# A change to a kernel

A Trainium2 kernel in Tile. Each change is traced through the code before it is run; then its result is given, and at the end why.

## The inputs

The reference program's inputs, by name, type and shape:

~~~text
x: float32 [4, 192, 128, 128]
L0_conv_w_qkv: float32 [768, 192, 1, 1]
L0_conv_w_dw: float32 [768, 1, 3, 3]
L0_conv_w_proj: float32 [192, 192, 1, 1]
L0_conv_w_fc1: float32 [12, 192, 1, 1]
L0_conv_b_fc1: float32 [12]
L0_conv_w_fc2: float32 [192, 12, 1, 1]
L0_conv_b_fc2: float32 [192]
L0_conv_temperature: float32 [8, 1, 1]
L1_conv_pos_w: float32 [192, 1, 3, 3]
L1_conv_pos_b: float32 [192]
L1_conv_qkv_w: float32 [576, 192]
L1_conv_proj_w: float32 [192, 192]
~~~

## The kernel

This version passes the check below. Lines that stand in the diff are not repeated here, as marked.

~~~python
from contextlib import ExitStack
import concourse.bass as bass
import concourse.tile as tile
from concourse import mybir
from concourse._compat import with_exitstack
F32 = mybir.dt.float32
BF16 = mybir.dt.bfloat16
AF = mybir.ActivationFunctionType
ALU = mybir.AluOpType
AX = mybir.AxisListType
B, C, H, W = 4, 192, 128, 128
HEADS0 = 8
CH0 = C // HEADS0
RED = 12
NPX = H * W
HALF = 96
G = 64
NG = 3
RB = 4
NB = H // RB
PX = RB * W
RING = 12
NT = 9
HD1 = 32
NS = NG * NT * 4
GT = NT * 4
QR = 28
def segments(row, n=RB):
    out, done = [], 0
    while done < n:
        slot = (row + done) % RING
        length = min(n - done, RING - slot)
# ... lines 33 to 50 stand in the diff
            nc.vector.scalar_tensor_tensor(
                out[:, o : o + n, :],
                ring[:, slot : slot + n, dx : dx + W],
                w[:, t : t + 1],
                out[:, o : o + n, :],
                ALU.mult,
                ALU.add,
            )
def rows3(t):
    return t.rearrange("p (r w) -> p r w", w=W)
@with_exitstack
def channel_attention_then_dilated_attention(ctx: ExitStack, tc: tile.TileContext, d, out: bass.AP):
# ... lines 63 to 142 stand in the diff
                    if i == NB - 1:
                        nc.vector.tensor_reduce(xrow[:, :, 0:1], xt[:, :, PX - W : PX], AX.X, ALU.add)
                if i == 0:
                    continue
# ... lines 147 to 270 stand in the diff
        rings = ctx.enter_context(tc.tile_pool(name="p2r", bufs=1))
        xp = ctx.enter_context(tc.tile_pool(name="p2x", bufs=3))
        w4 = ctx.enter_context(tc.tile_pool(name="p2a", bufs=4))
        w3 = ctx.enter_context(tc.tile_pool(name="p2b", bufs=3))
        w2 = ctx.enter_context(tc.tile_pool(name="p2c", bufs=2))
        w1 = ctx.enter_context(tc.tile_pool(name="p2d", bufs=1))
# ... lines 277 to 330 stand in the diff
                    mm3(pc, wp, m, xt, stop=False)
                    mm3(pc, mix, m, vs, start=False)
                    nc.scalar.activation(
                        hring[:, m, slot : slot + RB, 1 : W + 1], rows3(pc), AF.Identity, bias=bias[:, m : m + 1]
                    )
                if i == NB - 1:
                    nc.gpsimd.memset(hring[:, :, H % RING, :], 0.0)
            def position(i):
                ys = []
                for g in range(NG):
                    y = w4.tile([128, PX], F32, tag="y", name=f"y{p}_{i}_{g}")
                    dwconv_taps(
                        nc,
                        rows3(y),
                        hring[:, g],
                        posw[:, g, :],
                        i * RB,
                        lambda o, a, g=g: nc.scalar.activation(
                            o, a, AF.Identity, bias=posb[:, g : g + 1], scale=posw[:, g, 4:5]
                        ),
                    )
                    ys.append(y)
                return ys
            def qkv(i, ys):
                slot = i * RB % RING
                q = w2.tile([128, NG, PX], F32, tag="q", name=f"q{p}_{i}")
                qs[i] = q
                for g in range(NG):
                    pad = g + 1
                    for which, ring in ((0, None), (1, kring), (2, vring)):
                        pc = ps_c.tile([128, PX], F32, tag="pc", name=f"pq{p}_{i}_{g}_{which}")
                        mm3(pc, wqkv, which * NG + g, ys)
                        if ring is None:
                            nc.scalar.copy(q[:, g, :], pc)
                            continue
                        rows = ring[:, g, slot : slot + RB, :]
                        nc.scalar.copy(rows[:, :, 3 : 3 + W], rows3(pc))
                        nc.gpsimd.tensor_copy(rows[:, :, 3 - pad : 3], rows[:, :, 3 + pad : 3 : -1])
                        nc.gpsimd.tensor_copy(
                            rows[:, :, 3 + W : 3 + W + pad], rows[:, :, W + 1 : W + 1 - pad : -1]
                        )
                        cols = slice(3 - pad, 3 + W + pad)
                        if i == 0:
                            for r in range(1, pad + 1):
                                nc.gpsimd.tensor_copy(ring[:, g, RING - r, cols], ring[:, g, r, cols])
            def reflect_below():
                for g in range(NG):
                    pad = g + 1
                    cols = slice(3 - pad, 3 + W + pad)
                    for ring in (kring, vring):
                        for r in range(1, pad + 1):
                            nc.gpsimd.tensor_copy(
                                ring[:, g, (H - 1 + r) % RING, cols], ring[:, g, (H - 1 - r) % RING, cols]
                            )
            def windows(ring, i, g, t):
                dil = g + 1
                dy, dx = (t // 3 - 1) * dil, (t % 3 - 1) * dil
                for slot, n, o in segments(i * RB + dy):
                    yield ring[:, g, slot : slot + n, 3 + dx : 3 + dx + W], slice(o * W, (o + n) * W)
            def scores(i):
                q = qs.pop(i)
                sc = ps_s.tile([128, PX], F32, tag="sc", name=f"sc{p}_{i}")
                for n in range(NG * NT):
                    g, t = divmod(n, NT)
                    row, quad = divmod(n, 4)
                    prod = w3.tile([128, PX], F32, tag="prod", name=f"prod{p}_{i}_{n}")
                    for win, px in windows(kring, i, g, t):
                        nc.vector.tensor_mul(rows3(prod[:, px]), rows3(q[:, g, px]), win)
                    nc.tensor.matmul(
                        sc[quad * 32 : (quad + 1) * 32, :],
                        pick[:, QR - 4 * row : QR - 4 * row + 32],
                        prod,
                        start=row == 0,
                        stop=n + 4 >= NG * NT,
                    )
                s_sb = w1.tile([128, PX], F32, tag="s_sb", name=f"s{p}_{i}")
                nc.scalar.copy(s_sb, sc)
                return s_sb
            def softmax(i, s_sb):
                st = ps_s.tile([128, RB, NS], F32, tag="st", name=f"st{p}_{i}")
                for r in range(RB):
                    nc.tensor.matmul(st[:, r, :], s_sb[:, r * W : (r + 1) * W], order, start=True, stop=True)
                nh = RB * NG
                e = w2.tile([128, RB, NS], F32, tag="e", name=f"e{p}_{i}")
                mx = w2.tile([128, nh, 4], F32, tag="mx", name=f"mx{p}_{i}")
                sm = w2.tile([128, nh, 4], F32, tag="sm", name=f"sm{p}_{i}")
                by_tap = lambda a: a.rearrange("p r (g t f) -> p (r g) t f", t=NT, f=4)
                over = lambda a: a.rearrange("p r (g t f) -> p (r g) f t", t=NT, f=4)
                wide = lambda a: a.unsqueeze(2).to_broadcast([128, nh, NT, 4])
                nc.vector.tensor_reduce(mx, over(st), AX.X, ALU.max)
                nc.vector.tensor_sub(by_tap(e), by_tap(st), wide(mx))
                nc.scalar.activation(e, e, AF.Exp, scale=HD1**-0.5)
                nc.vector.reduce_sum(sm, over(e), axis=AX.X)
                nc.vector.reciprocal(sm, sm)
                nc.vector.tensor_mul(by_tap(e), by_tap(e), wide(sm))
                parts = w2.tile([128, RB, NG, 3, GT], BF16, tag="parts", name=f"parts{p}_{i}")
                part = lambda s: parts[:, :, :, s, :].rearrange("p r g c -> p (r g) c")
                whole = e.rearrange("p r (g c) -> p (r g) c", c=GT)
                nc.scalar.copy(part(0), whole)
                nc.vector.tensor_sub(whole, whole, part(0))
                nc.scalar.copy(part(1), whole)
                nc.vector.tensor_sub(part(2), whole, part(1))
                return parts
            def weights(i, parts):
                tr = []
                for g in range(NG):
                    pe = ps_s.tile([128, PX], BF16, tag="pe", name=f"pe{p}_{i}_{g}")
                    for r in range(RB):
                        nc.tensor.transpose(
                            pe[:NS, r * W : (r + 1) * W], parts[:, r, g].rearrange("p s c -> p (s c)"), ident16
                        )
                    e_sb = w1.tile([NS, PX], BF16, tag=f"e_sb{g}", name=f"e_sb{p}_{i}_{g}")
                    nc.scalar.copy(e_sb, pe[:NS, :])
                    tr.append(e_sb)
                return tr
            def mixed(i, e_sb):
                accs = []
                for g in range(NG):
                    acc = w4.tile([128, PX], F32, tag="acc", name=f"acc{p}_{i}_{g}")
                    for t in range(NT):
                        n = g * NT + t
                        ex = ps_e.tile([128, PX], F32, tag="ex", name=f"ex{p}_{i}_{n}")
                        nc.tensor.matmul(ex, spread[:, t, :], e_sb[g], start=True, stop=True)
                        term = acc
                        if t:
                            term = w3.tile([128, PX], F32, tag="term", name=f"term{p}_{i}_{n}")
                        for win, px in windows(vring, i, g, t):
                            nc.vector.tensor_mul(rows3(term[:, px]), rows3(ex[:, px]), win)
                        if t:
                            nc.gpsimd.tensor_add(acc, acc, term)
                    accs.append(acc)
                for m in range(NG):
                    pc = ps_c.tile([128, PX], F32, tag="pc", name=f"po{p}_{i}_{m}")
                    mm3(pc, wo, m, accs)
                    o = w3.tile([128, PX], F32, tag="o", name=f"o{p}_{i}_{m}")
                    nc.scalar.copy(o, pc)
                    for im in range(2):
                        nc.sync.dma_start(
                            out[2 * p + im, m * G : (m + 1) * G, i * RB : (i + 1) * RB, :].rearrange(
                                "c h w -> c (h w)"
# ... lines 471 to 480 stand in the diff
                    s_sb = scores(a)
                    e = softmax(a, s_sb)
                if 0 <= i - 1 < NB:
                    layer0(i - 1)
                if a >= 0:
                    e_sb = weights(a, e)
                ys = position(i - 2) if 0 <= i - 2 < NB else None
                if a >= 0:
                    mixed(a, e_sb)
                if ys is not None:
                    qkv(i - 2, ys)
# ... lines 492 to 498 stand in the diff
    order = np.zeros((128, NS), f)
    for col in range(NS):
        order[col // 4 % 4 * 32 + col // 16 * 4 + col % 4, col] = 1
    spread = np.zeros((3, NT, 4, NT, 4, HD1), f)
    for t in range(NT):
        for h in range(4):
            spread[:, t, h, t, h] = 1
# ... lines 506 to 513 stand in the diff
        "spread": spread.reshape(NS, NT, 128).astype(bf),
        "ident16": np.eye(128, dtype=f).astype(bf),
    }
def _laid_out(inputs):
    import numpy as np
    a = {k: np.asarray(v) for k, v in inputs.items()}
    wq = a["L0_conv_w_qkv"][:, :, 0, 0]
    dw = a["L0_conv_w_dw"][:, 0].reshape(4 * C, NT)
    wproj = a["L0_conv_w_proj"][:, :, 0, 0]
    w1 = a["L1_conv_qkv_w"]
    def halves(w):
        return w.reshape(2, HALF, -1).transpose(1, 0, 2)
    def twice(w):
        g = w.reshape(NG, G, -1).transpose(1, 0, 2)
        return np.concatenate([g, g])
    def pair(w):
        m = w.shape[0] // G
        t = w.reshape(m, G, NG, G).transpose(3, 2, 0, 1)
        z = np.zeros((2, G, NG, m, 2, G), w.dtype)
# ... lines 533 to 552 stand in the diff
        "wqkv": pair(w1),
        "wo": pair(a["L1_conv_proj_w"]),
        **_shapes_only(),
    }
    return {k: np.ascontiguousarray(v) for k, v in out.items()}
def build(arrays):
    import concourse.bacc as bacc
    nc = bacc.Bacc("TRN2", target_bir_lowering=False, num_devices=1)
    d = {
        n: nc.dram_tensor(f"in_{n}", a.shape, mybir.dt.from_np(a.dtype), kind="ExternalInput").ap()
        for n, a in arrays.items()
    }
    out = nc.dram_tensor("out_0", (B, C, H, W), F32, kind="ExternalOutput").ap()
    with tile.TileContext(nc) as tc:
        channel_attention_then_dilated_attention(tc, d, out)
    return nc
def kernel(**inputs):
    from concourse.bass_utils import run_bass_kernel_spmd
    arrays = _laid_out(inputs)
    nc = build(arrays)
    r = run_bass_kernel_spmd(nc, [{f"in_{n}": v for n, v in arrays.items()}], core_ids=[0])
    return r.results[0]["out_0"]
~~~

## The check

Each version is built for the chip and then run in the instruction-level simulator with its race detector on. The run must end, and the outputs must be finite and agree with the reference within bounds. A version can fail by a data race, a semaphore race, a deadlock, NaN or inf, wrong values, a read of memory that it has not written, or a refusal by the build. The simulator fills memory that was never written with NaN and refuses most reads of bytes that still belong to an earlier tile. Tile gives a tile its slot at its first write; tiles of one tag take their slots in the order in which the code first writes them, while other ready work may be reordered; a deadlock over slots is found when the kernel is built. The race detector takes semaphore waits and drains, with what follows from them, as order. Queue order serves between TensorE's matmuls and transposes, except in the row-tile case below; on another engine it does not order a compute instruction's write after an earlier compute instruction's read, whatever the distance. It also counts as data races, when nothing orders them, two engines on one PSUM bank and 32-partition quadrant, reads included; two matmuls from different row tiles of one tiling mode into one bank and quadrant; and two Pool instructions in which different Q7 cores both read or both write the same 16 partitions, the cores being counted from each operand's start partition. A wait on an engine's compute instruction covers its earlier compute instructions. Most reads of SBUF or PSUM bytes last written under another tensor's name are refused, padding included.

## Change 1, to the kernel above

~~~diff
--- before.py
+++ after.py
@@ -33,18 +33,11 @@
         out.append((slot, length, done))
         done += length
     return out
-def dwconv_taps(nc, out, ring, w, row, start, side=None):
+def dwconv_taps(nc, out, ring, w, row, start):
     slot = row % RING
     start(out, ring[:, slot : slot + RB, 1 : W + 1])
-    done = [4]
-    if side is not None:
-        for t in (3, 5):
-            term = rows3(side())
-            nc.scalar.activation(term, ring[:, slot : slot + RB, t - 3 : t - 3 + W], AF.Copy, scale=w[:, t : t + 1])
-            nc.gpsimd.tensor_add(out, out, term)
-            done.append(t)
     for t in range(NT):
-        if t in done:
+        if t == 4:
             continue
         dy, dx = t // 3 - 1, t % 3
         for slot, n, o in segments(row + dy):
@@ -63,80 +56,100 @@
     nc = tc.nc
     x = d["x"]
     const = ctx.enter_context(tc.tile_pool(name="const", bufs=1))
-    dram = ctx.enter_context(tc.tile_pool(name="dram", bufs=2, space=bass.MemoryType.DRAM))
+    dram = ctx.enter_context(tc.tile_pool(name="dram", bufs=1, space=bass.MemoryType.DRAM))
     def load(pool, name):
         t = pool.tile(list(d[name].shape), d[name].dtype, tag=name, name=name)
         nc.sync.dma_start(t, d[name])
         return t
-    ident = load(const, "ident")
     mixes, biases = [], []
     for p in range(B // 2):
         mix = const.tile([128, NG, NG, 128], F32, tag=f"mix{p}", name=f"mix{p}")
         nc.gpsimd.memset(mix, 0.0)
         mixes.append(mix)
         biases.append(const.tile([128, NG], F32, tag=f"bias{p}", name=f"bias{p}"))
-    first_pass(tc, d, x, load, dram, ident, mixes, biases)
-    second_pass(tc, d, x, load, ident, mixes, biases, out)
-def first_pass(tc, d, x, load, dram, ident, mixes, biases):
+    qk_dram = dram.tile([B, 2 * C, H, W], F32, tag="qk_dram", name="qk_dram")
+    v_dram = dram.tile([B, C, H, W], F32, tag="v_dram", name="v_dram")
+    mix_dram = dram.tile([B, C, C], F32, tag="mix_dram", name="mix_dram")
+    project(tc, d, x, load, qk_dram, v_dram, biases)
+    channel_attention(tc, d, load, qk_dram, mix_dram, mixes)
+    second_pass(tc, d, x, load, mixes, biases, v_dram, out)
+def project(tc, d, x, load, qk_dram, v_dram, biases):
     nc = tc.nc
     with ExitStack() as ctx:
         wts = ctx.enter_context(tc.tile_pool(name="p1w", bufs=1))
         rings = ctx.enter_context(tc.tile_pool(name="p1r", bufs=1))
         xs_p = ctx.enter_context(tc.tile_pool(name="p1x", bufs=4))
-        qk_p = ctx.enter_context(tc.tile_pool(name="p1q", bufs=6))
-        tr_p = ctx.enter_context(tc.tile_pool(name="p1t", bufs=6))
+        u_p = ctx.enter_context(tc.tile_pool(name="p1u", bufs=4))
+        v_p = ctx.enter_context(tc.tile_pool(name="p1v", bufs=6))
         junk_p = ctx.enter_context(tc.tile_pool(name="p1j", bufs=2))
-        side_p = ctx.enter_context(tc.tile_pool(name="p1z", bufs=6))
         st = ctx.enter_context(tc.tile_pool(name="p1s", bufs=2))
-        ps_u = ctx.enter_context(tc.tile_pool(name="p1pu", bufs=3, space=bass.MemoryType.PSUM))
-        ps_t = ctx.enter_context(tc.tile_pool(name="p1pt", bufs=3, space=bass.MemoryType.PSUM))
+        ps_u = ctx.enter_context(tc.tile_pool(name="p1pu", bufs=6, space=bass.MemoryType.PSUM))
         ps_g = ctx.enter_context(tc.tile_pool(name="p1pg", bufs=2, space=bass.MemoryType.PSUM))
-        wqk, dwqk = load(wts, "wqk"), load(wts, "dwqk")
-        wl, dwl = load(wts, "wl"), load(wts, "dwl")
-        wprojT, wprojI = load(wts, "wprojT"), load(wts, "eye")
+        wx, wx2, dwv = load(wts, "wx"), load(wts, "wx2"), load(wts, "dwv")
+        wl, wl2, dwl = load(wts, "wl"), load(wts, "wl2"), load(wts, "dwl")
+        wprojI, wprojT = load(wts, "eye"), load(wts, "wprojT")
         fc1T, bfc1, fc2T, bfc2 = (load(wts, n) for n in ("fc1T", "bfc1", "fc2T", "bfc2"))
-        tempr, mask = load(wts, "tempr"), load(wts, "mask")
         nc.vector.tensor_add(wprojI, wprojI, wprojT)
         ring = rings.tile([128, 3, RING, W + 2], F32, tag="ring", name="ring")
         nc.gpsimd.memset(ring, 0.0)
-        attn = rings.tile([HALF, 2, C], F32, tag="attn", name="attn")
-        nc.gpsimd.memset(attn, 0.0)
-        def first_tap(mt):
-            def start(o, i):
-                nc.scalar.activation(o, i, AF.Copy, scale=dwqk[:, mt, 4:5])
-            return start
-        def side():
-            return side_p.tile([128, PX], F32, tag="side", name="side")
-        for b in range(B):
-            gram = st.tile([HALF, 2, HALF], F32, tag="gram", name=f"gram{b}")
-            ssq = st.tile([128, 3, NB], F32, tag="ssq", name=f"ssq{b}")
-            xsum = st.tile([HALF, 2, NB], F32, tag="xsum", name=f"xsum{b}")
-            xcol = st.tile([HALF, 2, 2, H], F32, tag="xcol", name=f"xcol{b}")
-            xrow = st.tile([HALF, 2, 3], F32, tag="xrow", name=f"xrow{b}")
-            nc.gpsimd.memset(gram, 0.0)
+        for p in range(B // 2):
+            im0 = 2 * p
+            xsum = st.tile([128, 3, NB], F32, tag="xsum", name=f"xsum{p}")
+            xcol = st.tile([128, 3, 2, H], F32, tag="xcol", name=f"xcol{p}")
+            xrow = st.tile([128, 3, 3], F32, tag="xrow", name=f"xrow{p}")
             nc.gpsimd.memset(xrow, 0.0)
-            if b:
+            if p:
                 nc.gpsimd.memset(ring[:, :, RING - 1, :], 0.0)
             for i in range(NB + 1):
                 if i < NB:
-                    xt = xs_p.tile([HALF, 2, PX], F32, tag="xt", name=f"xt{b}_{i}")
+                    rows = slice(i * RB, (i + 1) * RB)
+                    xt = xs_p.tile([128, 3, PX], F32, tag="xt", name=f"xt{p}_{i}")
                     nc.sync.dma_start(
-                        xt, x[b, :, i * RB : (i + 1) * RB, :].rearrange("(s p) h w -> p s (h w)", p=HALF)
-                    )
+                        xt[:, 0:2, :], x[im0 : im0 + 2, 0:128, rows, :].rearrange("b c h w -> c b (h w)")
+                    )
+                    for im in range(2):
+                        nc.sync.dma_start(
+                            xt[im * G : (im + 1) * G, 2, :], x[im0 + im, 128:C, rows, :].rearrange("c h w -> c (h w)")
+                        )
                     slot = i * RB % RING
+                    us = [u_p.tile([128, 3, PX], F32, tag="us", name=f"us{p}_{i}_{im}") for im in range(2)]
                     for mt in range(3):
-                        pu = ps_u.tile([128, PX], F32, tag="pu", name=f"pu{b}_{i}_{mt}")
-                        for s in range(2):
-                            nc.tensor.matmul(
-                                pu, wqk[:, s, mt * 128 : (mt + 1) * 128], xt[:, s, :], start=s == 0, stop=s == 1
-                            )
-                        nc.scalar.copy(ring[:, mt, slot : slot + RB, 1 : W + 1], rows3(pu))
-                    for s in range(2):
-                        junk = junk_p.tile([128, PX], F32, tag="junk", name=f"jx{b}_{i}_{s}")
-                        nc.scalar.activation(junk[:HALF], xt[:, s, :], AF.Copy, accum_out=xsum[:, s, i : i + 1])
+                        cols = slice(mt * 128, (mt + 1) * 128)
+                        pus = [ps_u.tile([128, PX], F32, tag="pu", name=f"pu{p}_{i}_{mt}_{im}") for im in range(2)]
+                        for im in range(2):
+                            nc.tensor.matmul(pus[im], wx[:, cols], xt[:, im, :], start=True, stop=False)
+                        for im in range(2):
+                            half = slice(im * G, (im + 1) * G)
+                            nc.tensor.matmul(pus[im], wx2[half, cols], xt[half, 2, :], start=False, stop=True)
+                        for im in range(2):
+                            nc.scalar.copy(us[im][:, mt, :], pus[im])
+                    for im in range(2):
+                        nc.sync.dma_start(
+                            qk_dram[im0 + im, :, rows, :].rearrange("(m c) h w -> c m (h w)", c=128), us[im]
+                        )
+                    pus = [ps_u.tile([128, PX], F32, tag="pu", name=f"pv{p}_{i}_{im}") for im in range(3)]
+                    for im in range(2):
+                        nc.tensor.matmul(pus[im], wx[:, 2 * C : 2 * C + 128], xt[:, im, :], start=True, stop=False)
+                    for im in range(2):
+                        half = slice(im * G, (im + 1) * G)
+                        nc.tensor.matmul(
+                            pus[im], wx2[half, 2 * C : 2 * C + 128], xt[half, 2, :], start=False, stop=True
+                        )
+                    for im in range(2):
+                        half = slice(im * G, (im + 1) * G)
+                        nc.tensor.matmul(pus[2][half], wx[:, 2 * C + 128 :], xt[:, im, :], start=True, stop=False)
+                    for im in range(2):
+                        half = slice(im * G, (im + 1) * G)
+                        nc.tensor.matmul(
+                            pus[2][half], wx2[half, 2 * C + 128 :], xt[half, 2, :], start=False, stop=True
+                        )
+                    for k in range(3):
+                        nc.scalar.copy(ring[:, k, slot : slot + RB, 1 : W + 1], rows3(pus[k]))
+                    for k in range(3):
+                        junk = junk_p.tile([128, PX], F32, tag="junk", name=f"jx{p}_{i}_{k}")
+                        nc.scalar.activation(junk, xt[:, k, :], AF.Copy, accum_out=xsum[:, k, i : i + 1])
                         nc.gpsimd.tensor_copy(
-                            xcol[:, s, :, i * RB : (i + 1) * RB].rearrange("p c r -> p r c"),
-                            rows3(xt[:, s, :])[:, :, 0 : W : W - 1],
+                            xcol[:, k, :, rows].rearrange("p c r -> p r c"), rows3(xt[:, k, :])[:, :, 0 : W : W - 1]
                         )
                     if i == 0:
                         nc.vector.tensor_reduce(xrow[:, :, 2:3], xt[:, :, 0:W], AX.X, ALU.add)
@@ -147,124 +160,192 @@
                 j = i - 1
                 if i == NB:
                     nc.gpsimd.memset(ring[:, :, H % RING, :], 0.0)
-                qks = []
-                for mt in range(3):
-                    qk = qk_p.tile([128, PX], F32, tag="qk", name=f"qk{b}_{j}_{mt}")
-                    dwconv_taps(nc, rows3(qk), ring[:, mt], dwqk[:, mt, :], j * RB, first_tap(mt), side)
-                    junk = junk_p.tile([128, PX], F32, tag="junk", name=f"jq{b}_{j}_{mt}")
-                    nc.scalar.activation(junk, qk, AF.Square, accum_out=ssq[:, mt, j : j + 1])
-                    qks.append(qk)
-                pg = ps_g.tile([HALF, 2, HALF], F32, tag="pg", name=f"pg{b}_{j}")
-                qkTs = []
-                for r in range(RB):
-                    pt = ps_t.tile([128, 3, 128], F32, tag="pt", name=f"pt{b}_{j}_{r}")
-                    for mt in range(3):
-                        nc.tensor.transpose(pt[:, mt, :], qks[mt][:, r * W : (r + 1) * W], ident)
-                    qkT = tr_p.tile([128, 2 * C], F32, tag="qkT", name=f"qkT{b}_{j}_{r}")
-                    nc.scalar.copy(qkT, pt.rearrange("p m c -> p (m c)"))
-                    qkTs.append(qkT)
-                for s in range(2):
-                    for r in range(RB):
-                        nc.tensor.matmul(
-                            pg[:, s, :],
-                            qkTs[r][:, s * HALF : (s + 1) * HALF],
-                            qkTs[r][:, C + s * HALF : C + (s + 1) * HALF],
-                            start=r == 0,
-                            stop=r == RB - 1,
-                        )
-                nc.vector.tensor_add(gram, gram, pg)
-            small = lambda shape, name: st.tile(shape, F32, tag=name, name=f"{name}{b}")
+                vts = v_p.tile([128, 3, PX], F32, tag="vts", bufs=3, name=f"v{p}_{j}")
+                for k in range(3):
+                    dwconv_taps(
+                        nc,
+                        rows3(vts[:, k, :]),
+                        ring[:, k],
+                        dwv[:, k, :],
+                        j * RB,
+                        lambda o, a, k=k: nc.scalar.activation(o, a, AF.Copy, scale=dwv[:, k, 4:5]),
+                    )
+                rows = slice(j * RB, (j + 1) * RB)
+                nc.sync.dma_start(
+                    v_dram[im0 : im0 + 2, 0:128, rows, :].rearrange("b c h w -> c b (h w)"), vts[:, 0:2, :]
+                )
+                for im in range(2):
+                    nc.sync.dma_start(
+                        v_dram[im0 + im, 128:C, rows, :].rearrange("c h w -> c (h w)"), vts[im * G : (im + 1) * G, 2, :]
+                    )
+            gate_bias(nc, st, ps_g, p, xsum, xcol, xrow, wl, wl2, dwl, fc1T, bfc1, fc2T, bfc2, wprojI, biases[p])
+def gate_bias(nc, st, ps_g, p, xsum, xcol, xrow, wl, wl2, dwl, fc1T, bfc1, fc2T, bfc2, wprojI, bias):
+    small = lambda shape, name: st.tile(shape, F32, tag=name, name=f"{name}{p}")
+    tot = small([128, 3], "tot")
+    nc.vector.reduce_sum(tot, xsum, axis=AX.X)
+    col = small([128, 3, 2], "col")
+    nc.vector.reduce_sum(col, xcol, axis=AX.X)
+    reach = small([128, 3, 3, 3], "reach")
+    cut = small([128, 3, 3, 2], "cut")
+    nc.vector.tensor_sub(reach[:, :, :, 1], tot.unsqueeze(2).to_broadcast([128, 3, 3]), xrow)
+    for e, c in enumerate((1, 0)):
+        nc.vector.tensor_copy(cut[:, :, :, e], col[:, :, c : c + 1].to_broadcast([128, 3, 3]))
+        nc.vector.tensor_sub(cut[:, :, 0, e], cut[:, :, 0, e], xcol[:, :, c, H - 1])
+        nc.vector.tensor_sub(cut[:, :, 2, e], cut[:, :, 2, e], xcol[:, :, c, 0])
+        nc.vector.tensor_sub(reach[:, :, :, 2 * e], reach[:, :, :, 1], cut[:, :, :, e])
+    taps = lambda a: a.rearrange("p y x -> p (y x)")
+    pl = ps_g.tile([HALF, 2, 2, NT], F32, tag="pg", name=f"pl{p}")
+    for m in range(2):
+        cols = slice(m * HALF, (m + 1) * HALF)
+        for im in range(2):
+            half = slice(im * G, (im + 1) * G)
+            nc.tensor.matmul(pl[:, m, im, :], wl[:, cols], taps(reach[:, im]), start=True, stop=False)
+            nc.tensor.matmul(pl[:, m, im, :], wl2[half, cols], taps(reach[half, 2]), start=False, stop=True)
+    lt = small([HALF, 2, 2, NT], "lt")
+    nc.vector.tensor_mul(lt, pl, dwl.unsqueeze(2).to_broadcast([HALF, 2, 2, NT]))
+    pool = small([HALF, 2, 2], "pool")
+    nc.vector.reduce_sum(pool, lt, axis=AX.X)
+    nc.vector.tensor_scalar_mul(pool, pool, 1.0 / NPX)
+    pf = ps_g.tile([RED, 2], F32, tag="pg", name=f"pf{p}")
+    for s in range(2):
+        nc.tensor.matmul(pf, fc1T[:, s, :], pool[:, s, :], start=s == 0, stop=s == 1)
+    hid = small([RED, 2], "hid")
+    nc.vector.tensor_scalar(hid, pf, bfc1, 0.0, ALU.add, ALU.max)
+    pf2 = ps_g.tile([HALF, 2, 2], F32, tag="pg", name=f"pf2{p}")
+    for m in range(2):
+        nc.tensor.matmul(pf2[:, m, :], fc2T[:, m * HALF : (m + 1) * HALF], hid, start=True, stop=True)
+    gate, sig = small([HALF, 2, 2], "gate"), small([HALF, 2, 2], "sig")
+    nc.vector.tensor_add(gate, pf2, bfc2.unsqueeze(2).to_broadcast([HALF, 2, 2]))
+    nc.scalar.activation(sig, gate, AF.Sigmoid)
+    nc.vector.tensor_mul(gate, gate, sig)
+    pb = ps_g.tile([128, NG], F32, tag="pg", name=f"pb{p}")
+    for im in range(2):
+        for m in range(NG):
+            for s in range(2):
+                nc.tensor.matmul(
+                    pb[im * G : (im + 1) * G, m : m + 1],
+                    wprojI[:, s, m * G : (m + 1) * G],
+                    gate[:, s, im : im + 1],
+                    start=s == 0,
+                    stop=s == 1,
+                )
+    nc.vector.tensor_copy(bias, pb)
+def channel_attention(tc, d, load, qk_dram, mix_dram, mixes):
+    nc = tc.nc
+    with ExitStack() as ctx:
+        wts = ctx.enter_context(tc.tile_pool(name="paw", bufs=1))
+        band_p = ctx.enter_context(tc.tile_pool(name="pab", bufs=4))
+        u_p = ctx.enter_context(tc.tile_pool(name="pau", bufs=4))
+        q_p = ctx.enter_context(tc.tile_pool(name="paq", bufs=1))
+        k_p = ctx.enter_context(tc.tile_pool(name="pak", bufs=1))
+        st = ctx.enter_context(tc.tile_pool(name="pas", bufs=2))
+        fin = ctx.enter_context(tc.tile_pool(name="paf", bufs=1))
+        ps_c = ctx.enter_context(tc.tile_pool(name="papc", bufs=4, space=bass.MemoryType.PSUM))
+        ps_g = ctx.enter_context(tc.tile_pool(name="papg", bufs=2, space=bass.MemoryType.PSUM))
+        ps_s = ctx.enter_context(tc.tile_pool(name="paps", bufs=2, space=bass.MemoryType.PSUM))
+        same, fold, ones = load(wts, "same"), load(wts, "fold"), load(wts, "ones")
+        wph, tempr = load(wts, "wph"), load(wts, "temp")
+        logits = fin.tile([CH0, B, HEADS0, CH0], F32, tag="logits", name="logits")
+        nq = fin.tile([CH0, B, HEADS0], F32, tag="nq", name="nq")
+        nk = fin.tile([CH0, B, HEADS0, CH0], F32, tag="nk", name="nk")
+        def convolved(hd, which, pool):
+            c0 = which * C + hd * CH0
+            full = pool.tile([128, B, W, CH0], F32, tag="conv", name=f"conv{which}_{hd}")
+            stats = st.tile([128, B, CH0, 6], F32, tag=f"stats{which}", name=f"stats{which}_{hd}")
+            for c4 in range(0, CH0, 4):
+                band = band_p.tile([128, 4, 3, 128], F32, tag="band", name=f"band{which}_{hd}_{c4}")
+                nc.sync.dma_start(band, d["bands"][:, c0 + c4 : c0 + c4 + 4])
+                u = u_p.tile([128, 4, B, W], F32, tag="u", name=f"u{which}_{hd}_{c4}")
+                for b in range(B):
+                    nc.sync.dma_start(
+                        u[:, :, b, :], qk_dram[b, c0 + c4 : c0 + c4 + 4].rearrange("c h w -> h c w")
+                    )
+                for c in range(4):
+                    pc = ps_c.tile([128, B, W], F32, tag="pc", name=f"pc{which}_{hd}_{c4}_{c}")
+                    nc.tensor.matmul(pc, band[:, c, 1, :], u[:, c], start=True, stop=False)
+                    nc.tensor.matmul(
+                        pc[:, :, 1:W], band[:, c, 0, :], u[:, c, :, 0 : W - 1], start=False, stop=False
+                    )
+                    nc.tensor.matmul(
+                        pc[:, :, 0 : W - 1], band[:, c, 2, :], u[:, c, :, 1:W], start=False, stop=True
+                    )
+                    nc.scalar.copy(full[:, :, :, c4 + c], pc)
+                    for b in range(B):
+                        nc.vector.bn_stats(stats[:, b, c4 + c, :], pc[:, b, :])
+            flat = stats.rearrange("p b c s -> p (b c) s")
+            sq = st.tile([128, B, CH0], F32, tag=f"sq{which}", name=f"sq{which}_{hd}")
+            sqf = sq.rearrange("p b c -> p (b c)")
+            nc.vector.tensor_mul(flat[:, :, 1:5:3], flat[:, :, 1:5:3], flat[:, :, 1:5:3])
+            nc.vector.tensor_add(sqf, flat[:, :, 1], flat[:, :, 4])
+            nc.vector.tensor_scalar_mul(sqf, sqf, float(W // 2))
+            nc.vector.tensor_add(sqf, sqf, flat[:, :, 2])
+            nc.vector.tensor_add(sqf, sqf, flat[:, :, 5])
+            return full, sq
+        def products(hd, q, sq, k, sk):
+            gram = ps_g.tile([HALF, B, HALF], F32, tag="gram", name=f"gram{hd}")
+            for b in range(B):
+                for w in range(0, W, 4):
+                    four = lambda a: a[:, b, w : w + 4, :].rearrange("p w c -> p (w c)")
+                    nc.tensor.matmul(gram[:, b, :], four(q), four(k), start=w == 0, stop=w + 4 == W)
+            kept = st.tile([HALF, B, CH0, 4], F32, tag="kept", name=f"kept{hd}")
+            nc.vector.tensor_mul(
+                kept,
+                gram.rearrange("p b (w c) -> p b c w", w=4),
+                same.unsqueeze(1).unsqueeze(1).to_broadcast([HALF, B, CH0, 4]),
+            )
+            part = st.tile([HALF, B * CH0], F32, tag="part", name=f"part{hd}")
+            nc.vector.reduce_sum(part, kept.rearrange("p b c w -> p (b c) w"), axis=AX.X)
+            sm = ps_s.tile([CH0, 2 * B * CH0 + B], F32, tag="sm", name=f"sm{hd}")
+            nc.tensor.matmul(sm[:, : B * CH0], fold, part, start=True, stop=True)
+            nc.tensor.matmul(
+                sm[:, B * CH0 : 2 * B * CH0], ones[:, :CH0], sk.rearrange("p b c -> p (b c)"), start=True, stop=True
+            )
+            for b in range(B):
+                nc.tensor.matmul(
+                    sm[:, 2 * B * CH0 + b : 2 * B * CH0 + b + 1], sq[:, b, :], ones[:, :1], start=True, stop=True
+                )
+            by_image = lambda a: a.rearrange("p (b c) -> p b c", b=B)
+            nc.vector.tensor_copy(logits[:, :, hd, :], by_image(sm[:, : B * CH0]))
+            nc.vector.tensor_copy(nk[:, :, hd, :], by_image(sm[:, B * CH0 : 2 * B * CH0]))
+            nc.vector.tensor_copy(nq[:, :, hd], sm[:, 2 * B * CH0 :])
+        for hd in range(HEADS0):
+            q, sq = convolved(hd, 0, q_p)
+            k, sk = convolved(hd, 1, k_p)
+            products(hd, q, sq, k, sk)
+        for n in (nq, nk):
+            flat = n.rearrange("p b h -> p (b h)") if n is nq else n.rearrange("p b h c -> p (b h c)")
+            nc.scalar.activation(flat, flat, AF.Sqrt)
+            nc.vector.tensor_scalar_max(flat, flat, 1e-12)
+            nc.vector.reciprocal(flat, flat)
+        nc.vector.tensor_mul(nq, nq, tempr.unsqueeze(1).to_broadcast([CH0, B, HEADS0]))
+        nh = B * HEADS0
+        rows = logits.rearrange("p b h c -> p (b h) c")
+        wide = lambda a: a.unsqueeze(2).to_broadcast([CH0, nh, CH0])
+        nc.vector.tensor_mul(rows, rows, nk.rearrange("p b h c -> p (b h) c"))
+        nc.vector.tensor_mul(rows, rows, wide(nq.rearrange("p b h -> p (b h)")))
+        top, tot = fin.tile([CH0, nh], F32, tag="top", name="top"), fin.tile([CH0, nh], F32, tag="tot", name="tot")
+        nc.vector.tensor_reduce(top, rows, AX.X, ALU.max)
+        nc.vector.tensor_sub(rows, rows, wide(top))
+        nc.scalar.activation(rows, rows, AF.Exp)
+        nc.vector.reduce_sum(tot, rows, axis=AX.X)
+        nc.vector.reciprocal(tot, tot)
+        nc.vector.tensor_mul(rows, rows, wide(tot))
+        for b in range(B):
+            mixed = fin.tile([CH0, HEADS0, C], F32, tag="mixed", bufs=2, name=f"mixed{b}")
+            for hd in range(0, HEADS0, 2):
+                pm = ps_c.tile([128, B, W], F32, tag="pc", name=f"pm{b}_{hd}")
+                two = pm.rearrange("p b w -> p (b w)")[:CH0, : 2 * C].rearrange("p (h o) -> p h o", h=2)
+                for e in range(2):
+                    nc.tensor.matmul(two[:, e, :], logits[:, b, hd + e, :], wph[:, hd + e, :], start=True, stop=True)
+                nc.vector.tensor_copy(mixed[:, hd : hd + 2, :], two)
+            nc.sync.dma_start(mix_dram[b].rearrange("(h c) o -> c h o", c=CH0), mixed)
             p0 = (b % 2) * G
-            mix, bias = mixes[b // 2], biases[b // 2]
-            rn = small([128, 3], "rn")
-            nc.vector.reduce_sum(rn, ssq, axis=AX.X)
-            nc.scalar.activation(rn, rn, AF.Sqrt)
-            nc.vector.tensor_scalar_max(rn, rn, 1e-12)
-            nc.vector.reciprocal(rn, rn)
-            rnd = dram.tile([2 * C], F32, tag="rnd", name=f"rnd{b}")
-            nc.sync.dma_start(rnd.rearrange("(m p) -> p m", p=128), rn)
-            rq = small([HALF, 2], "rq")
-            rk = small([HALF, C], "rk")
-            nc.sync.dma_start(rq, rnd[0:C].rearrange("(s p) -> p s", p=HALF))
-            nc.sync.dma_start(rk, rnd[C : 2 * C].unsqueeze(0).to_broadcast([HALF, C]))
-            nc.vector.tensor_mul(rq, rq, tempr)
-            for s in range(2):
-                a = small([HALF, HALF], "a")
-                nc.vector.scalar_tensor_tensor(
-                    a, gram[:, s, :], rq[:, s : s + 1], rk[:, s * HALF : (s + 1) * HALF], ALU.mult, ALU.mult
+            for k in range(NG):
+                nc.sync.dma_start(
+                    mixes[b // 2][p0 : p0 + G, k, :, p0 : p0 + G],
+                    mix_dram[b, k * G : (k + 1) * G, :].rearrange("c (m o) -> c m o", o=G),
                 )
-                nc.vector.tensor_add(a, a, mask)
-                nm, sm = small([HALF, 1], "nm"), small([HALF, 1], "sm")
-                nc.vector.tensor_reduce(nm, a, AX.X, ALU.max, negate=True)
-                nc.scalar.activation(a, a, AF.Exp, bias=nm, accum_out=sm)
-                nc.vector.reciprocal(sm, sm)
-                nc.vector.tensor_scalar_mul(attn[:, s, s * HALF : (s + 1) * HALF], a, sm)
-            for k in range(NG):
-                pm = ps_u.tile([128, PX], F32, tag="pu", name=f"pm{b}_{k}")
-                for s in range(2):
-                    nc.tensor.matmul(
-                        pm[p0 : p0 + G, :C],
-                        attn[:, s, k * G : (k + 1) * G],
-                        wprojT[:, s, :],
-                        start=s == 0,
-                        stop=s == 1,
-                    )
-                nc.vector.tensor_copy(
-                    mix[p0 : p0 + G, k, :, p0 : p0 + G], pm[p0 : p0 + G, :C].rearrange("p (m o) -> p m o", o=G)
-                )
-            tot = small([HALF, 2], "tot")
-            nc.vector.reduce_sum(tot, xsum, axis=AX.X)
-            col = small([HALF, 2, 2], "col")
-            nc.vector.reduce_sum(col, xcol, axis=AX.X)
-            reach = small([HALF, 2, 3, 3], "reach")
-            cut = small([HALF, 2, 3, 2], "cut")
-            nc.vector.tensor_sub(reach[:, :, :, 1], tot.unsqueeze(2).to_broadcast([HALF, 2, 3]), xrow)
-            for e, c in enumerate((1, 0)):
-                nc.vector.tensor_copy(cut[:, :, :, e], col[:, :, c : c + 1].to_broadcast([HALF, 2, 3]))
-                nc.vector.tensor_sub(cut[:, :, 0, e], cut[:, :, 0, e], xcol[:, :, c, H - 1])
-                nc.vector.tensor_sub(cut[:, :, 2, e], cut[:, :, 2, e], xcol[:, :, c, 0])
-                nc.vector.tensor_sub(reach[:, :, :, 2 * e], reach[:, :, :, 1], cut[:, :, :, e])
-            pool = small([HALF, 2], "pool")
-            pl = ps_g.tile([HALF, 2, HALF], F32, tag="pg", name=f"pl{b}")
-            for m in range(2):
-                for s in range(2):
-                    nc.tensor.matmul(
-                        pl[:, m, :NT],
-                        wl[:, s, m * HALF : (m + 1) * HALF],
-                        reach[:, s].rearrange("p y x -> p (y x)"),
-                        start=s == 0,
-                        stop=s == 1,
-                    )
-            lt = small([HALF, 2, NT], "lt")
-            nc.vector.tensor_mul(lt, pl[:, :, :NT], dwl)
-            nc.vector.reduce_sum(pool, lt, axis=AX.X)
-            nc.vector.tensor_scalar_mul(pool, pool, 1.0 / NPX)
-            pf = ps_g.tile([HALF, 2, HALF], F32, tag="pg", name=f"pf{b}")
-            for s in range(2):
-                nc.tensor.matmul(pf[:RED, 0, 0:1], fc1T[:, s, :], pool[:, s : s + 1], start=s == 0, stop=s == 1)
-            hid = small([RED, 1], "hid")
-            nc.vector.tensor_scalar(hid, pf[:RED, 0, 0:1], bfc1, 0.0, ALU.add, ALU.max)
-            pf2 = ps_g.tile([HALF, 2, HALF], F32, tag="pg", name=f"pf2{b}")
-            for m in range(2):
-                nc.tensor.matmul(
-                    pf2[:, m, 0:1], fc2T[:, m * HALF : (m + 1) * HALF], hid, start=True, stop=True
-                )
-            gate, sig = small([HALF, 2], "gate"), small([HALF, 2], "sig")
-            nc.vector.tensor_add(gate, pf2[:, :, 0], bfc2)
-            nc.scalar.activation(sig, gate, AF.Sigmoid)
-            nc.vector.tensor_mul(gate, gate, sig)
-            pb = ps_t.tile([128, 3, 128], F32, tag="pt", name=f"pb{b}")
-            for m in range(NG):
-                for s in range(2):
-                    nc.tensor.matmul(
-                        pb[p0 : p0 + G, m, 0:1],
-                        wprojI[:, s, m * G : (m + 1) * G],
-                        gate[:, s : s + 1],
-                        start=s == 0,
-                        stop=s == 1,
-                    )
-            nc.vector.tensor_copy(bias[p0 : p0 + G, :], pb[p0 : p0 + G, :, 0])
-def second_pass(tc, d, x, load, ident, mixes, biases, out):
+def second_pass(tc, d, x, load, mixes, biases, v_dram, out):
     nc = tc.nc
     with ExitStack() as ctx:
         wts = ctx.enter_context(tc.tile_pool(name="p2w", bufs=1))
@@ -277,54 +358,32 @@
         ps_c = ctx.enter_context(tc.tile_pool(name="p2pc", bufs=2, space=bass.MemoryType.PSUM))
         ps_e = ctx.enter_context(tc.tile_pool(name="p2pe", bufs=3, space=bass.MemoryType.PSUM))
         ps_s = ctx.enter_context(tc.tile_pool(name="p2ps", bufs=1, space=bass.MemoryType.PSUM))
-        wv, wp, wqkv, wo = (load(wts, n) for n in ("wv", "wp", "wqkv", "wo"))
-        dwv, posw, posb = (load(wts, n) for n in ("dwv", "posw", "posb"))
+        wp, wqkv, wo = (load(wts, n) for n in ("wp", "wqkv", "wo"))
+        posw, posb = (load(wts, n) for n in ("posw", "posb"))
         pick, order, spread, ident16 = (load(wts, n) for n in ("pick", "order", "spread", "ident16"))
         nc.vector.tensor_scalar_add(posw[:, :, 4], posw[:, :, 4], 1.0)
-        uring = rings.tile([128, NG, RING, W + 2], F32, tag="uring", name="uring")
         hring = rings.tile([128, NG, RING, W + 2], F32, tag="hring", name="hring")
         kring = rings.tile([128, NG, RING, W + 6], F32, tag="kring", name="kring")
         vring = rings.tile([128, NG, RING, W + 6], F32, tag="vring", name="vring")
-        nc.gpsimd.memset(uring, 0.0)
         nc.gpsimd.memset(hring, 0.0)
         def mm3(ps, w, m, rhs, start=True, stop=True):
             for k in range(NG):
                 nc.tensor.matmul(ps, w[:, k, m, :], rhs[k], start=start and k == 0, stop=stop and k == NG - 1)
         for p in range(B // 2):
             mix, bias = mixes[p], biases[p]
-            xts, qs = {}, {}
+            qs = {}
             if p:
-                nc.gpsimd.memset(uring[:, :, RING - 1, :], 0.0)
                 nc.gpsimd.memset(hring[:, :, RING - 1, :], 0.0)
-            def conv_v(i):
+            def layer0(i):
                 xt = xp.tile([128, NG, PX], F32, tag="xt", name=f"x{p}_{i}")
-                for im in range(2):
-                    nc.sync.dma_start(
-                        xt[im * G : (im + 1) * G],
-                        x[2 * p + im, :, i * RB : (i + 1) * RB, :].rearrange("(g c) h w -> c g (h w)", c=G),
-                    )
-                xts[i] = [xt[:, k, :] for k in range(NG)]
-                slot = i * RB % RING
-                for m in range(NG):
-                    pc = ps_c.tile([128, PX], F32, tag="pc", name=f"pu{p}_{i}_{m}")
-                    mm3(pc, wv, m, xts[i])
-                    nc.scalar.copy(uring[:, m, slot : slot + RB, 1 : W + 1], rows3(pc))
-                if i == NB - 1:
-                    nc.gpsimd.memset(uring[:, :, H % RING, :], 0.0)
-            def layer0(i):
-                vs = []
-                for g in range(NG):
-                    v = w3.tile([128, PX], F32, tag="v", name=f"v{p}_{i}_{g}")
-                    dwconv_taps(
-                        nc,
-                        rows3(v),
-                        uring[:, g],
-                        dwv[:, g, :],
-                        i * RB,
-                        lambda o, a, g=g: nc.scalar.activation(o, a, AF.Copy, scale=dwv[:, g, 4:5]),
-                    )
-                    vs.append(v)
-                xt = xts.pop(i)
+                vt = xp.tile([128, NG, PX], F32, tag="vt", name=f"v{p}_{i}")
+                for t, of in ((xt, x), (vt, v_dram)):
+                    for im in range(2):
+                        nc.sync.dma_start(
+                            t[im * G : (im + 1) * G],
+                            of[2 * p + im, :, i * RB : (i + 1) * RB, :].rearrange("(g c) h w -> c g (h w)", c=G),
+                        )
+                xt, vs = ([t[:, k, :] for k in range(NG)] for t in (xt, vt))
                 slot = i * RB % RING
                 for m in range(NG):
                     pc = ps_c.tile([128, PX], F32, tag="pc", name=f"ph{p}_{i}_{m}")
@@ -471,10 +530,8 @@
                             ),
                             o[im * G : (im + 1) * G, :],
                         )
-            for i in range(NB + 4):
+            for i in range(1, NB + 4):
                 a = i - 4
-                if i < NB:
-                    conv_v(i)
                 if a == NB - 1:
                     reflect_below()
                 if a >= 0:
@@ -492,7 +549,6 @@
 def _shapes_only():
     import numpy as np
     f = np.float32
-    head = np.arange(HALF) // CH0
     eye = np.eye(C, dtype=f).reshape(2, HALF, C).transpose(1, 0, 2)
     pick = np.zeros((128, QR + 32), f)
     pick[np.arange(128), QR + np.arange(128) // HD1] = 1
@@ -506,8 +562,9 @@
     import ml_dtypes
     bf = ml_dtypes.bfloat16
     return {
-        "ident": np.eye(128, dtype=f),
-        "mask": np.where(head[:, None] == head[None, :], 0.0, -1e30).astype(f),
+        "same": np.repeat(np.eye(4, dtype=f), CH0, axis=0),
+        "fold": np.tile(np.eye(CH0, dtype=f), (4, 1)),
+        "ones": np.ones((128, CH0), f),
         "eye": eye,
         "pick": pick,
         "order": order,
@@ -533,20 +590,32 @@
         z[0, :, :, :, 0] = t
         z[1, :, :, :, 1] = t
         return z.reshape(128, NG, m, 128)
+    def rest(w):
+        return np.concatenate([w[128:], w[128:]])
+    def by_tile(w):
+        return np.stack([w[:128], w[:128], rest(w)], axis=1)
+    bands = np.zeros((H, 2 * C, 3, H), dw.dtype)
+    taps = dw[: 2 * C].reshape(2 * C, 3, 3)
+    for dy in range(3):
+        o = np.arange(max(0, 1 - dy), min(H, H + 1 - dy))
+        bands[o + dy - 1, :, :, o] = taps[:, dy, :]
+    wx = wq[: 3 * C].T
     out = {
         "x": a["x"],
-        "wqk": halves(wq[: 2 * C].T),
-        "dwqk": dw[: 2 * C].reshape(3, 128, NT).transpose(1, 0, 2),
-        "wl": halves(wq[3 * C :].T),
+        "wx": wx[:128],
+        "wx2": rest(wx),
+        "bands": bands,
+        "wl": wq[3 * C :].T[:128],
+        "wl2": rest(wq[3 * C :].T),
         "dwl": halves(dw[3 * C :]),
         "wprojT": halves(wproj.T),
         "fc1T": halves(a["L0_conv_w_fc1"][:, :, 0, 0].T),
         "bfc1": a["L0_conv_b_fc1"].reshape(RED, 1),
         "fc2T": a["L0_conv_w_fc2"][:, :, 0, 0].T,
         "bfc2": a["L0_conv_b_fc2"].reshape(2, HALF).T,
-        "tempr": np.repeat(a["L0_conv_temperature"].reshape(-1), CH0).reshape(2, HALF).T,
-        "wv": pair(wq[2 * C : 3 * C]),
-        "dwv": twice(dw[2 * C : 3 * C]),
+        "temp": np.broadcast_to(a["L0_conv_temperature"].reshape(1, HEADS0), (CH0, HEADS0)),
+        "wph": wproj.T.reshape(HEADS0, CH0, C).transpose(1, 0, 2),
+        "dwv": by_tile(dw[2 * C : 3 * C]),
         "wp": pair(wproj),
         "posw": twice(a["L1_conv_pos_w"].reshape(C, NT)),
         "posb": twice(a["L1_conv_pos_b"].reshape(C, 1))[:, :, 0],
~~~

### Trace

1. The diff, hunk by hunk.
- Hunk 1: `dwconv_taps` loses the `side` path; all eight off-centre taps go to VectorE.
- Hunk 2: DRAM tiles `qk_dram`, `v_dram`, `mix_dram`; `project` handles two images per trip; `xt` becomes [128, 3, 512]; PSUM pool `p1pu` has 6 bufs, `p1pg` 2; new matmuls on partition halves with `wx2`.
- Hunk 3: `vts` and stores to `v_dram`; new `gate_bias` (PSUM tiles `pl`, `pf`, `pf2`, `pb`, tag "pg"); new `channel_attention` (tags "pc" 4, "gram" 2, "sm" 2; `bn_stats`; DMA into `mixes`).
- Hunk 4: `second_pass` drops `uring` and `conv_v`; `layer0` loads `xt` and `vt`.
- Hunk 5: loop starts at i = 1.
- Hunks 6 to 8: host arrays `same`, `fold`, `ones`, `wx`, `wx2`, `bands`, `wl`, `wl2`, `temp`, `wph`, `dwv`.

2. PSUM banks. `project`: 6 + 2 = 8. `pl` holds 2·2·9 = 36 fp32 per partition, under one bank. `channel_attention`: `pc` 4·128 = 512 fp32, `gram` 4·96 = 384, `sm` 2·96 + 4 = 196; 4 + 2 + 2 = 8 banks. Both fit.

3. SBUF per partition. `channel_attention`: band 6 KiB × 4 = 24; u 8 KiB × 4 = 32; two `conv` tiles of 4·128·24·4 B = 48 KiB each, 96; `mixed` 6 KiB × 2 = 12; `wph` 6; `logits` and `nk` 3 each; stats 2304 B × 2 tags × 2 = 9; `kept` 3; the rest about 3; const about 9. Total near 200 KiB, about 8 KiB below 208. `second_pass` gains `vt` (18 KiB) and loses `uring` (18.3 KiB), `wv` and tag "v". Space closes.

4. Removed `side` block: ScalarE wrote `term`, GpSimd added it to `out`. Those cross-engine edges go with their instructions. Taps 0–3 and 5–8 now follow `start` on the same `out`, which Tile tracks; `if t == 4: continue` skips only the tap `start` wrote.

5. q/k matmuls in `project`, i = 0, mt = 0. Shapes: `wx` [128, 576], `wx2` [128, 576]. Order on TensorE: full-K into `pus[0]`, full-K into `pus[1]`, then `wx2[0:64]` into `pus[0]`, `wx2[64:128]` into `pus[1]`. The last two are different row tiles of the 64-row mode. Do they share a bank? `pus[0]` and `pus[1]` are two live tiles, so two banks. The same holds for mt = 1, 2 and for the v columns 384:512. Closed by `pus = [ps_u.tile(...) for im in range(2)]`.

6. `pus[2]`: one bank, four matmuls with `wx[:, 512:576]`. The first two have `start=True` on `pus[2][0:64]` and `pus[2][64:128]`. Does the second start clear the first group's bits? The Trainium skill, "PSUM — Partial Sum Buffer", states that a first matmul clears bits only on the quadrants it writes; these are quadrants 0–1 against 2–3. The two closing matmuls use row tiles 0 and 64 in one bank, but row tile 0 writes quadrants 0–1 and row tile 64 writes quadrants 2–3. Same bank, disjoint quadrants: outside the rule of the check.

7. Slot reuse of "pu": nine tiles per trip over six slots. A reused bank is first written by a full-K `start=True` matmul that waits on the ScalarE copy releasing the earlier tile. The `us` tiles take two of four slots per trip and are released by their stores; no cycle over slots appears.

8. Ring and `v_dram`. i = 0 writes slots 0–3; i = 1 writes 4–7 and convolves j = 0 from slots 11, 0–4; slot 11 is zeroed by the memset. i = 32 zeroes slot 128 % 12 = 8 and j = 31 reads rows 123–128, slots 3–8. `vts[:, 0:2]` holds channels 0–127 per image and `vts[half, 2]` channels 128–191, matching `by_tile`. All 192 channels of `v_dram` are written before `layer0` reads them.

9. `gate_bias`, p = 0, tile `pl` [96, 2, 2, 9], a single tile in a single bank. The lines:
`nc.tensor.matmul(pl[:, m, im, :], wl[:, cols], taps(reach[:, im]), start=True, stop=False)`
`nc.tensor.matmul(pl[:, m, im, :], wl2[half, cols], taps(reach[half, 2]), start=False, stop=True)`
Sequence: (m0, im0) full K, columns 0–8; (m0, im0) operands at partitions 0–63, columns 0–8; (m0, im1) full K, columns 9–17; (m0, im1) operands at partitions 64–127, columns 9–17; then m = 1 on columns 18–26 and 27–35.
Accumulation bits first: each group ends before the next `start=True`, so sums are intact.

10. Row tiles in `pl`. The second and fourth matmuls both have K = 64, M = 96: one tiling mode. The Trainium skill, "TensorE: Matmul & The Clock Gate", states that the row tile follows the start partition of the operands, here 0 and 64. Both write partitions 0–95, quadrants 0–2, of the same bank. The Trainium skill, "PSUM — Partial Sum Buffer", states that different row tiles may not use one bank at once and that software must synchronise them. Is there a semaphore between the two? Tile gives two TensorE instructions queue order only. A wait of the fourth matmul on another engine would help only if it followed from the second matmul's completion. Its operands are `wl2`, loaded at the start, and `reach`, finished by VectorE before any `pl` matmul; the first reader, `tensor_mul(lt, pl, ...)`, comes after all eight. The third matmul is in the full-array mode; it lies between them in the queue but is neither a wait nor a drain, and the check denies queue order across row tiles. The pair is unordered on one bank and quadrant, at p = 0, m = 0, on every schedule.

11. Rest of `gate_bias`: `pf`, `pf2`, `pb` take all operands from partition 0, one row tile. `pb` halves are column tiles with sequential groups.

12. `convolved`: `nc.scalar.copy(full..., pc)` and `bn_stats(..., pc[:, b, :])` are two engines reading one bank. Tile serialises a same-bank pair of two engines within a tensor, which orders them. The three matmuls write strided outputs `pc[:, :, 1:W]` and `pc[:, :, 0:W-1]` after a `start=True` covering all 512 columns. `bands[o + dy - 1, :, :, o]` gives row-in by row-out, as lhsT needs. The six-field layout of `bn_stats` (count, mean, M2, twice) is assumed by `flat[:, :, 1:5:3]`; the Trainium skill does not say.

13. `products`: `gram[:, b, :]` groups run one after another; `same` keeps the diagonal w blocks and `fold` sums them. `mixed` gives [attention column, output], matching the earlier `mix` layout. In `second_pass`, i = 0 did only `conv_v(0)`, so starting at 1 drops nothing else.

14. Weighing. Space, slots and operands give no build refusal in the printed lines, though step 3 is close. The unordered row-tile pair in `pl` (step 10) is met at the end of the first image pair, before `channel_attention`, and does not depend on schedule; its one doubt is the full-array matmul in between. The `bn_stats` layout is only possible, and later. The forecast is a data race, a PSUM bank conflict on `pl`.

Verdict before the run: it fails with a data race (chance of passing: 24 in 100).

### Result

The version failed with a data race.

~~~text
PsumBankConflict: PSUM bank conflict (core 0): PE WRITE(pl0_3086) and the earlier PE WRITE(pl0_3086) both use PSUM bank 6, partitions 0-31, and nothing orders them: the earlier instruction is PE instruction #699 and engine PE is only synchronized with PE instructions through #691. PSUM collision: two Tensor Engine matmuls from different row tiles (stationary operands at SBUF partitions 0 and 64, tiling mode 64x128) write the same PSUM bank quadrant (partitions 0-95 and 0-95) without ordering. The PE array runs different row tiles of one tiling mode concurrently; on trn2 this is NRT error 1004 (PSUM_COLLISION) at 4 or more fp32 columns per matmul and silently wrong sums at 1-2 columns.
Prior Instruction I-3088 :  PE Matmult out=[dt.float32@pl0_3086_set:[[36, 96], [1, 9]]] in=[dt.float32@reach0_3075_set+18:[[27, 64], [1, 9]], dt.float32@wl2_104_set:[[192, 64], [1, 96]]] start_tensor_calc=False stop_tensor_calc=True tile_size=(64, 128) tile_position=(0, 0) 
Current Instruction I-3090 :  PE Matmult out=[dt.float32@pl0_3086_set+9:[[36, 96], [1, 9]]] in=[dt.float32@reach0_3075_set+1746:[[27, 64], [1, 9]], dt.float32@wl2_104_set+12288:[[192, 64], [1, 96]]] start_tensor_calc=False stop_tensor_calc=True tile_size=(64, 128) tile_position=(64, 0) 
~~~

## Trying a fix

Step 10 already found this fault. I-3088 at tile_position (0, 0) and I-3090 at (64, 0) are its second and fourth matmuls into pl0_3086, bank 6; PE #699 is synchronised only through #691. A repair must give each row tile its own PSUM tile.

~~~diff
--- before.py
+++ after.py
@@ -195,13 +195,14 @@
         nc.vector.tensor_sub(reach[:, :, :, 2 * e], reach[:, :, :, 1], cut[:, :, :, e])
     taps = lambda a: a.rearrange("p y x -> p (y x)")
-    pl = ps_g.tile([HALF, 2, 2, NT], F32, tag="pg", name=f"pl{p}")
+    pls = [ps_g.tile([HALF, 2, NT], F32, tag="pg", name=f"pl{p}_{im}") for im in range(2)]
     for m in range(2):
         cols = slice(m * HALF, (m + 1) * HALF)
         for im in range(2):
             half = slice(im * G, (im + 1) * G)
-            nc.tensor.matmul(pl[:, m, im, :], wl[:, cols], taps(reach[:, im]), start=True, stop=False)
-            nc.tensor.matmul(pl[:, m, im, :], wl2[half, cols], taps(reach[half, 2]), start=False, stop=True)
+            nc.tensor.matmul(pls[im][:, m, :], wl[:, cols], taps(reach[:, im]), start=True, stop=False)
+            nc.tensor.matmul(pls[im][:, m, :], wl2[half, cols], taps(reach[half, 2]), start=False, stop=True)
     lt = small([HALF, 2, 2, NT], "lt")
-    nc.vector.tensor_mul(lt, pl, dwl.unsqueeze(2).to_broadcast([HALF, 2, 2, NT]))
+    for im in range(2):
+        nc.vector.tensor_mul(lt[:, :, im, :], pls[im], dwl)
     pool = small([HALF, 2, 2], "pool")
     nc.vector.reduce_sum(pool, lt, axis=AX.X)
~~~

In the 64-row mode, row tile 0 now writes only `pls[0]` and row tile 64 only `pls[1]`, two live tiles in two banks. Tag "pg" has two slots, so the pool stays at two banks and the total at eight. `pf` waits for the first multiply, which needs no later slot, so no cycle arises. The multiplies fill all of `lt`. The remaining risk is `channel_attention`, unconfirmed by the run: its `bn_stats` layout, DRAM round trips and numerics could hide a second fault. Chance of passing: 82 in 100.

The patched version passed the check.

The run confirms that the patch clears the conflict on `pl` and that the rest of the change passes; the patched version was not run on a chip. It is a cure: row tiles 0 and 64 of the 64-row mode now write different banks. No part of the change is given up; `pf` already needed both multiplies through `pool`. No printed line shows another place to mend.

The cause's "PE #699 is synchronised only through #691" is misread: #699 is the earlier matmul, and it is engine PE that is synchronized through #691. Its "must give each row tile its own PSUM tile" is too strong: a real wait between the two would also order them.

## Why change 1 failed

The rule is in the message and in the Trainium skill, "PSUM — Partial Sum Buffer": two row tiles of one tiling mode must not write one bank and quadrant unsynchronised, whichever columns they address. Before the change, the `pl` matmuls all took operands from partition 0, so they shared one row tile. On a chip the skill gives error 1004 at four or more columns, and these matmuls have nine; whether they overlap in time across the full-K matmul was not run.

The trace in hindsight. Step 10 decided it, and it holds. Step 6 has a slip: of the four matmuls into `pus[2]`, only the first two take `wx[:, 512:576]`, and the closing two take `wx2`. Step 12 has another: two of its three matmuls write the strided outputs, and the third is the `start=True` one that covers all 512 columns. The result settles the doubt of step 14: the full-array matmul between the pair does not count as order. The patched version changes only the `pl` lines and passes, so it also bears out for the simulator the conclusion of step 3 that the space closes, the `pus[2]` halves of step 6 and the `bn_stats` layout that step 12 left as an assumption. Step 3 used rounded terms. The remark of step 13 on `second_pass` can be checked, since the listing and the diff together print the whole loop, and at i = 0 it called only `conv_v(0)`.

To carry over. When a change splits a contraction into matmuls of one tiling mode whose operands start at different row tiles, here partitions 0 and 64, list for each PSUM tile which row tiles write which quadrants. Different columns of the same bank do not separate two row tiles that share a quadrant, and the check does not take a full-array matmul in between as order. Separate banks, separate quadrants, or a wait that follows from the first matmul's completion do.
